# Step assignment of the first GNN layer's four pipeline stages in the software-pipelined schedule

A Trainium2 kernel in raw Bass, reviewed for correctness before it was run.

## The reference

~~~python
import numpy as np
import jax
import jax.numpy as jnp
def _softmax(x, axis=-1):
    return jax.nn.softmax(x, axis=axis)
def _gelu(x):
    return jax.nn.gelu(x, approximate=True)
def _silu(x):
    return jax.nn.silu(x)
def _sigmoid(x):
    return jax.nn.sigmoid(x)
def _layernorm(x, axis=-1, eps=1e-05):
    m = jnp.mean(x, axis=axis, keepdims=True)
    v = jnp.var(x, axis=axis, keepdims=True)
    return (x - m) / jnp.sqrt(v + eps)
def _scatter_add(tgt, idx, src, axis=0):
    return tgt.at[idx].add(src)
def _segment_sum(src, seg, n):
    return jax.ops.segment_sum(src, seg, n)
kernel_name = 'mk_adj_preln_d2_adj_r2_726514'
def setup_inputs(seed: int=0):
    np.random.seed(seed)
    _w = jnp.asarray
    def _rec_inputs():
        import jax
        import jax.numpy as jnp
        _gk = jax.random.key(seed)
        x = 7.22e-05 + 1 * jax.random.normal(jax.random.fold_in(_gk, 1), (128, 128, 256), jnp.float32)
        _w = (1.0 + jnp.arange(128, dtype=jnp.float32)) ** (-0.5)
        _w = _w / _w.mean()
        _pij = jnp.clip(0.03125 * _w[:, None] * _w[None, :], 0.0, 1.0)
        _a = jax.random.uniform(jax.random.fold_in(_gk, 2), (128, 128, 128)) < _pij
        adj = _a.astype(jnp.int32)
        return (x, adj)
    x, adj = _rec_inputs()
    def _L0_gnn_setup():
        import jax, jax.numpy as jnp
        import numpy as np
        ALPHA = 0.2
        NEG_INF = -1000000000.0
        key = jax.random.key(seed)
        k1, k2, k3, k4 = jax.random.split(key, 4)
        B, N, IN, OUT = (8, 1024, 256, 32)
        graph_input = jax.random.normal(k1, (B, N, IN), dtype=jnp.float32)
        adj = jax.random.randint(k2, (B, N, N), 0, 2, dtype=jnp.int32)
        W_fc = jax.random.normal(k3, (OUT, IN), dtype=jnp.float32) * (1.0 / np.sqrt(IN))
        W_attn = jax.random.normal(k4, (1, 2 * OUT), dtype=jnp.float32) * (1.0 / np.sqrt(2 * OUT))
        return {'graph_input': graph_input, 'adj': adj, 'W_fc': W_fc, 'W_attn': W_attn}
    _L0_gnn_all = _L0_gnn_setup()
    _L0_gnn_in = {k: v for k, v in _L0_gnn_all.items() if k in ('W_fc', 'W_attn')}
    del _L0_gnn_all
    def _L1_gnn_setup():
        import jax, jax.numpy as jnp
        import numpy as np
        L = 3
        D = 256
        B, N = (8, 512)
        EPS = 1e-05
        def layernorm(x, gamma, beta):
            mu = jnp.mean(x, axis=-1, keepdims=True)
            var = jnp.var(x, axis=-1, keepdims=True)
            return (x - mu) * jax.lax.rsqrt(var + EPS) * gamma + beta
        key = jax.random.key(seed)
        ks = jax.random.split(key, 12)
        s = 1.0 / np.sqrt(D)
        node_features = jax.random.normal(ks[0], (B, N, D), dtype=jnp.float32)
        adjacency_matrix = jax.random.randint(ks[1], (B, N, N), 0, 2, dtype=jnp.int32)
        return {'node_features': node_features, 'adjacency_matrix': adjacency_matrix, 'attn_w': jax.random.normal(ks[2], (L, 2 * D), dtype=jnp.float32) * (1.0 / np.sqrt(2 * D)), 'attn_b': jax.random.normal(ks[3], (L,), dtype=jnp.float32) * 0.01, 'W1': jax.random.normal(ks[4], (L, D, 4 * D), dtype=jnp.float32) * s, 'b1': jnp.zeros((L, 4 * D), dtype=jnp.float32), 'W2': jax.random.normal(ks[5], (L, 4 * D, D), dtype=jnp.float32) * (1.0 / np.sqrt(4 * D)), 'b2': jnp.zeros((L, D), dtype=jnp.float32), 'g1': jnp.ones((L, D), dtype=jnp.float32), 'beta1': jnp.zeros((L, D), dtype=jnp.float32), 'g2': jnp.ones((L, D), dtype=jnp.float32), 'beta2': jnp.zeros((L, D), dtype=jnp.float32)}
    _L1_gnn_all = _L1_gnn_setup()
    _L1_gnn_in = {k: v for k, v in _L1_gnn_all.items() if k in ('attn_w', 'attn_b', 'W1', 'b1', 'W2', 'b2', 'g1', 'beta1', 'g2', 'beta2')}
    del _L1_gnn_all
    return {'x': x, 'adj': adj, 'L0_gnn_W_fc': _L0_gnn_in['W_fc'], 'L0_gnn_W_attn': _L0_gnn_in['W_attn'], 'L1_gnn_attn_w': _L1_gnn_in['attn_w'], 'L1_gnn_attn_b': _L1_gnn_in['attn_b'], 'L1_gnn_W1': _L1_gnn_in['W1'], 'L1_gnn_b1': _L1_gnn_in['b1'], 'L1_gnn_W2': _L1_gnn_in['W2'], 'L1_gnn_b2': _L1_gnn_in['b2'], 'L1_gnn_g1': _L1_gnn_in['g1'], 'L1_gnn_beta1': _L1_gnn_in['beta1'], 'L1_gnn_g2': _L1_gnn_in['g2'], 'L1_gnn_beta2': _L1_gnn_in['beta2']}
def reference(x, adj, L0_gnn_W_fc, L0_gnn_W_attn, L1_gnn_attn_w, L1_gnn_attn_b, L1_gnn_W1, L1_gnn_b1, L1_gnn_W2, L1_gnn_b2, L1_gnn_g1, L1_gnn_beta1, L1_gnn_g2, L1_gnn_beta2):
    import jax
    import jax.numpy as jnp
    def _L0_gnn_ref(graph_input, adj, W_fc, W_attn):
        import jax, jax.numpy as jnp
        import numpy as np
        ALPHA = 0.2
        NEG_INF = -1000000000.0
        h = jnp.einsum('bni,oi->bno', graph_input, W_fc)
        out_dim = W_fc.shape[0]
        a1 = W_attn[0, :out_dim]
        a2 = W_attn[0, out_dim:]
        f1 = jnp.einsum('bno,o->bn', h, a1)
        f2 = jnp.einsum('bno,o->bn', h, a2)
        scores = jax.nn.leaky_relu(f1[:, :, None] + f2[:, None, :], negative_slope=ALPHA)
        scores = jnp.where(adj == 0, NEG_INF, scores)
        attn = jax.nn.softmax(scores, axis=2)
        h_prime = jnp.einsum('bnm,bmi->bni', attn, graph_input)
        return jax.nn.elu(h_prime)
    def _L1_gnn_ref(node_features, adjacency_matrix, attn_w, attn_b, W1, b1, W2, b2, g1, beta1, g2, beta2):
        import jax, jax.numpy as jnp
        import numpy as np
        L = 3
        D = 256
        B, N = (8, 512)
        EPS = 1e-05
        def layernorm(x, gamma, beta):
            mu = jnp.mean(x, axis=-1, keepdims=True)
            var = jnp.var(x, axis=-1, keepdims=True)
            return (x - mu) * jax.lax.rsqrt(var + EPS) * gamma + beta
        n = adjacency_matrix.shape[-1]
        mask = adjacency_matrix.astype(jnp.float32) + jnp.eye(n, dtype=jnp.float32) > 0
        x = node_features
        d = x.shape[-1]
        for l in range(attn_w.shape[0]):
            si = x @ attn_w[l, :d]
            sj = x @ attn_w[l, d:]
            scores = si[:, :, None] + sj[:, None, :] + attn_b[l]
            scores = jnp.where(scores >= 0, scores, 0.2 * scores)
            scores = jnp.where(mask, scores, -jnp.inf)
            attn = jax.nn.softmax(scores, axis=-1)
            agg = jnp.einsum('bij,bjd->bid', attn, x)
            h = layernorm(x + agg, g1[l], beta1[l])
            ff = jax.nn.gelu(h @ W1[l] + b1[l], approximate=False) @ W2[l] + b2[l]
            x = layernorm(h + ff, g2[l], beta2[l])
        return x
    h = jnp.maximum(_layernorm(x, axis=-1), 0.0)
    x = x + _L0_gnn_ref(h, adj, L0_gnn_W_fc, L0_gnn_W_attn)
    h = jnp.maximum(_layernorm(x, axis=-1), 0.0)
    x = x + _L1_gnn_ref(h, adj, L1_gnn_attn_w, L1_gnn_attn_b, L1_gnn_W1, L1_gnn_b1, L1_gnn_W2, L1_gnn_b2, L1_gnn_g1, L1_gnn_beta1, L1_gnn_g2, L1_gnn_beta2)
    return x
_drawn_inputs = setup_inputs
def setup_inputs(seed=0):
    import zlib
    import numpy as np
    out = dict(_drawn_inputs(seed))
    spreads = {'L1_gnn_b1': (0.0, 0.1),
     'L1_gnn_b2': (0.0, 0.1),
     'L1_gnn_g1': (1.0, 0.2),
     'L1_gnn_beta1': (0.0, 0.1),
     'L1_gnn_g2': (1.0, 0.2),
     'L1_gnn_beta2': (0.0, 0.1)}
    factors = {'L1_gnn_attn_b': 64.0}
    for name, (base, spread) in spreads.items():
        noise = np.random.default_rng([zlib.crc32(name.encode()), seed]).standard_normal(out[name].shape)
        drawn = base * np.exp(spread * noise) if base else spread * noise
        out[name] = jnp.asarray(drawn.astype(out[name].dtype))
    for name, factor in factors.items():
        out[name] = (out[name] * factor).astype(out[name].dtype)
    return out
~~~

## The kernel before

This version passed the check below.

Parts that the change does not touch are left out, as marked.

~~~python
from contextlib import ExitStack
import concourse.bass as bass
from concourse import mybir
ALU = mybir.AluOpType
ACT = mybir.ActivationFunctionType
AX = mybir.AxisListType.X
F32 = mybir.dt.float32
F32R = mybir.dt.float32r
BF16 = mybir.dt.bfloat16
I32 = mybir.dt.int32
P = 128
T = 4
EPS = 1e-5
SLOPE = 0.2
BIG = 2.0 ** 100
class Step:
    def __init__(self, s, off=0, off0=0):
        self.s, self.off, self.off0 = s, off, off0
    def nth(self, unit, per=1, j=None):
        return unit * per + (per if j is None else j) + self.off * per
    def nth0(self, group, per=1, j=None):
        return group * per + (per if j is None else j) + self.off0 * per
def build(nc, x, adj, w_fc, w_attn0, attn_w, attn_b, w1, b1, w2, b2, g1, beta1, g2, beta2, out):
    B, N, D = x.shape
    L = w1.shape[0]
    F = w1.shape[2]
    O = w_fc.shape[0]
    K1 = D // P
    C = F // P
    G = B // T
    CH = 8
    PER = L * CH
    FILL = 7
    U = L * G
    assert N == P and K1 == 2 and C == 8 and L == 3 and G % CH == 0
    def layer(n):
        return n % PER // CH
    def group(n):
        return n // PER * CH + n % CH
    x_u = x.rearrange("(g t) n d -> g n t d", t=T)
    adj_u = adj.rearrange("(g t) n m -> g n t m", t=T)
    out_u = out.rearrange("(g t) n d -> g n t d", t=T)
    xs_u = nc.dram_tensor("x_scratch", (L * G, P, T, D), F32, kind="Internal").ap()
    r_u = nc.dram_tensor("r_scratch", (G, P, T, D), F32, kind="Internal").ap()
    m_u = nc.dram_tensor("m_scratch", (G, P, T, P // 2), I32, kind="Internal").ap()
    ctx = ExitStack()
    with ctx:
        def sb(name, shape, dt=F32):
            return ctx.enter_context(nc.sbuf_tensor(name, shape, dt))
        def sem(name):
            return ctx.enter_context(nc.semaphore(name))
        w1_hi = sb("w1_hi", [P, L, K1, F], F32R)
        w1_lo = sb("w1_lo", [P, L, K1, F], F32R)
        w2_hi = sb("w2_hi", [P, L, C, D], F32R)
        w2_lo = sb("w2_lo", [P, L, C, D], F32R)
        b1_eff = sb("b1_eff", [P, L, C])
        g1_row = sb("g1_row", [P, L, D])
        bb_row = sb("bb_row", [P, L, D])
        g2_row = sb("g2_row", [P, L, D])
        beta2_row = sb("beta2_row", [P, L, D])
        aw_row = sb("aw_row", [P, L, 2 * D])
        ab_col = sb("ab_col", [P, L])
        g1_col = sb("g1_col", [P, L, K1])
        beta1_col = sb("beta1_col", [P, L, K1])
        b1_col = sb("b1_col", [P, L, C])
        a_col = sb("a_col", [O, 2])
        v_row = sb("v_row", [P, 2, D])
        ident = sb("ident", [P, P])
        ident_b = sb("ident_b", [P, P], BF16)
        eye_i = sb("eye_i", [P, P], I32)
        neg_half = sb("neg_half", [P, T])
        spare = sb("spare", [P, 2 + T])
        xb = [sb(f"xb{i}", [P, T, D]) for i in range(2)]
        hb = [sb(f"hb{i}", [P, T, D]) for i in range(2)]
        zt_hi = sb("zt_hi", [P, K1, T * P], F32R)
        zt_lo = sb("zt_lo", [P, K1, T * P], F32R)
        g_hi = sb("g_hi", [P, C, T * P], F32R)
        g_lo = sb("g_lo", [P, C, T * P], F32R)
        e1 = sb("e1", [P, T, P])
        et = sb("et", [P, T, P])
        wfc = et[0:O, :, :].rearrange("p t m -> p (t m)")[:, 0:D]
        ub = sb("ub", [P, T, D])
        vb = sb("vb", [P, T, D])
        xo = sb("xo", [P, T, D])
        adj_i = sb("adj_i", [P, T, P], I32)
        m1 = [sb(f"m1_{i}", [P, T, P], BF16) for i in range(2)]
        m_new = sb("m_new", [P, T, P], BF16)
        dots = [sb(f"dots_{i}", [P, 2, T]) for i in range(2)]
        junk = ub
        small = sb("small", [P, 4, T])
        cc = sb("cc", [P, 2, T])
        rsum = sb("rsum", [P, T])
        rinv = sb("rinv", [P, T])
        st1 = sb("st1", [P, T, 6])
        mv1 = sb("mv1", [P, T, 2])
        ve1 = sb("ve1", [P, T])
        rs1 = sb("rs1", [P, T])
        st2 = sb("st2", [P, T, 6])
        mv2 = sb("mv2", [P, T, 2])
        ve2 = sb("ve2", [P, T])
        rs2 = sb("rs2", [P, T])
        nm2 = sb("nm2", [P, T])
        xin = [sb(f"xin{i}", [P, T, D]) for i in range(2)]
        h0 = [sb(f"h0_{i}", [P, T, D]) for i in range(2)]
        elu_r = sb("elu_r", [P, T, D])
        et0 = sb("et0", [P, T, P])
        e0 = sb("e0", [P, T, P])
        m0 = sb("m0", [P, T, P], BF16)
        dots0 = sb("dots0", [P, 2, T])
        small0 = sb("small0", [P, 4, T])
        cc0 = sb("cc0", [P, 2, T])
        rsum0 = sb("rsum0", [P, T])
        rinv0 = sb("rinv0", [P, T])
        st3 = sb("st3", [P, T, 6])
        mv3 = sb("mv3", [P, T, 2])
        ve3 = sb("ve3", [P, T])
        rs3 = sb("rs3", [P, T])
        nm3 = sb("nm3", [P, T])
        st4 = sb("st4", [P, T, 6])
        mv4 = sb("mv4", [P, T, 2])
        ve4 = sb("ve4", [P, T])
        rs4 = sb("rs4", [P, T])
        nm4 = sb("nm4", [P, T])
        HC = C // 2
        raw1 = [xb, [ub, vb]]
        raw2 = [hb, [xo, elu_r]]
        bank = [ctx.enter_context(nc.psum_tensor(f"bank{i}", [P, 512], F32)) for i in range(4)]
        ps_y = bank[2:4]
        turn = [0, 2, 3, 1, 2, 0, 3, 1]
        ps_s = ctx.enter_context(nc.psum_tensor("ps_s", [P, T * P], F32))
        ps_s0 = ctx.enter_context(nc.psum_tensor("ps_s0", [P, T * P], F32))
        ps_u = [ctx.enter_context(nc.psum_tensor(f"ps_u{i}", [P, 512], F32)) for i in range(2)]
        const_in = sem("const_in")
        rows_in = sem("rows_in")
        w_in = [sem(f"w_in{l}") for l in range(L)]
        zeroed = sem("zeroed")
        ident_ready = sem("ident_ready")
        b1_ps = sem("b1_ps")
        v_ps = sem("v_ps")
        pro = sem("pro")
        w_hi_ready = sem("w_hi_ready")
        w_ready = sem("w_ready")
        b1_ready = sem("b1_ready")
        adj_in = sem("adj_in")
        x_in = sem("x_in")
        y_out = sem("y_out")
        r_in = sem("r_in")
        m_in = sem("m_in")
        m_out = sem("m_out")
        h_out = sem("h_out")
        xin_in = sem("xin_in")
        xr_in = sem("xr_in")
        r_out = sem("r_out")
        masks_sum = sem("masks_sum")
        masks_ready = sem("masks_ready")
        dots_ready = sem("dots_ready")
        scores_ready = sem("scores_ready")
        max_steps = sem("max_steps")
        cc_ready = sem("cc_ready")
        e12_ready = sem("e12_ready")
        e_ready = sem("e_ready")
        rinv_ready = sem("rinv_ready")
        et_ps = sem("et_ps")
        et_ready = sem("et_ready")
        agg_done = sem("agg_done")
        u_done = sem("u_done")
        st1_ready = sem("st1_ready")
        mv1_ready = sem("mv1_ready")
        ve1_ready = sem("ve1_ready")
        rs1_ready = sem("rs1_ready")
        z_ready = sem("z_ready")
        h_scaled = sem("h_scaled")
        h_ready = sem("h_ready")
        zt_ps = sem("zt_ps")
        zt_hi_ready = sem("zt_hi_ready")
        zt_lo_ready = sem("zt_lo_ready")
        ff1_done = sem("ff1_done")
        g_hi_ready = sem("g_hi_ready")
        gelu_done = sem("gelu_done")
        g_lo_ready = sem("g_lo_ready")
        ff2_done = sem("ff2_done")
        v_done = sem("v_done")
        st2_ready = sem("st2_ready")
        mv2_ready = sem("mv2_ready")
        ve2_ready = sem("ve2_ready")
        rs2_ready = sem("rs2_ready")
        nm2_ready = sem("nm2_ready")
        z2_ready = sem("z2_ready")
        xo_scaled = sem("xo_scaled")
        xo_shifted = sem("xo_shifted")
        xo_ready = sem("xo_ready")
        masks0_ready = sem("masks0_ready")
        dots0_ready = sem("dots0_ready")
        scores0_ready = sem("scores0_ready")
        max0_steps = sem("max0_steps")
        cc0_ready = sem("cc0_ready")
        e12_0_ready = sem("e12_0_ready")
        e0_ready = sem("e0_ready")
        rinv0_ready = sem("rinv0_ready")
        et0_ps = sem("et0_ps")
        et0_ready = sem("et0_ready")
        agg0_done = sem("agg0_done")
        elu_parts = sem("elu_parts")
        elu_sum = sem("elu_sum")
        x1_ready = sem("x1_ready")
        st3_ready = sem("st3_ready")
        mv3_ready = sem("mv3_ready")
        ve3_ready = sem("ve3_ready")
        rs3_ready = sem("rs3_ready")
        nm3_ready = sem("nm3_ready")
        x_made = sem("x_made")
        st4_ready = sem("st4_ready")
        mv4_ready = sem("mv4_ready")
        ve4_ready = sem("ve4_ready")
        rs4_ready = sem("rs4_ready")
        nm4_ready = sem("nm4_ready")
        h0_ready = sem("h0_ready")
        def live(u):
            return 0 <= u < U
        def early_step(v):
            return v - FILL if v < CH else 2 + L * (v - CH)
        stage_of = {early_step(v) + j: {} for v in range(G) for j in range(4)}
        for v in range(G):
            for j in range(4):
                stage_of[early_step(v) + j][j] = v
        def early(s):
            return stage_of.get(s, {}).get(0)
        def middle(s):
            return stage_of.get(s, {}).get(1)
        def late(s):
            return stage_of.get(s, {}).get(2)
        def end(s):
            return stage_of.get(s, {}).get(3)
        XO_IDLE = 5
        def ahead(v):
            return v > CH
        def only_middle(s):
            return middle(s) is not None and early(s) is None and late(s) is None
        def residual_x(v):
            return xin[1] if v < CH else xin[0]
        def made(v):
            return xo if v < XO_IDLE else xin[1] if v < CH else h0[v % 2]
        def low_done(eng, st, s, c):
            eng.wait_ge(g_lo_ready, st.nth(s, C, c + 1))
        def pick(units, st, u):
            if isinstance(st.off, int):
                return units[u]
            return units[bass.ds(st.off0 + u, 1)].rearrange("o n t d -> (o n) t d")
        def steps(eng, body, rest, s_rest):
            for s in range(-FILL, PER):
                if s == s_rest:
                    rest()
                body(Step(s))
            n = G // CH - 2
            with eng.Fori(0, n) as i:
                i = nc.s_assert_within(i, 0, n - 1, skip_runtime_bounds_check_because="the loop ends before n")
                for s in range(PER, 2 * PER):
                    body(Step(s, i * PER, i * CH))
            for s in range(U - PER, U + 2):
                body(Step(s))
        def by_graph(eng, dst, src, other, op):
            for t in range(T):
                ins = eng.tensor_tensor(dst[:, t, :], src[:, t, :], other(t), op)
            return ins
        def affine(eng, st, u):
            l = layer(u)
            last = l == L - 1
            eng.wait_ge(z2_ready, st.nth(u))
            by_graph(eng, xo, xo, lambda t: g2_row[:, l, :], ALU.mult).then_inc(xo_scaled, 1)
            eng.wait_ge(xo_scaled, st.nth(u))
            by_graph(eng, xo, xo, lambda t: beta2_row[:, l, :], ALU.add).then_inc(xo_shifted if last else xo_ready, 1)
        def residual(eng, st, u):
            if layer(u) == L - 1:
                eng.wait_ge(xo_shifted, st.nth0(group(u)))
                eng.wait_ge(r_in, 16 * st.nth0(group(u)))
                by_graph(eng, xo, xo, lambda t: xin[1][:, t, :], ALU.add).then_inc(xo_ready, 1)
        block = ctx.enter_context(nc.Block())
        @block.sync
        def _(sp):
            def spread(v):
                return v.partition_broadcast(P)
            sp.dma_start(a_col[:, :], w_attn0.rearrange("o (h k) -> k (o h)", h=2),
                         allow_slow_non_contiguous=True).then_inc(const_in, 16)
            sp.dma_start(wfc, w_fc).then_inc(const_in, 16)
            sp.dma_start(beta1_col[:, :, :], beta1.rearrange("l (k p) -> p l k", p=P),
                         allow_slow_non_contiguous=True).then_inc(const_in, 16)
            sp.dma_start(g1_col[:, :, :], g1.rearrange("l (k p) -> p l k", p=P),
                         allow_slow_non_contiguous=True).then_inc(const_in, 16)
            sp.dma_start(b1_col[:, :, :], b1.rearrange("l (c p) -> p l c", p=P),
                         allow_slow_non_contiguous=True).then_inc(const_in, 16)
            def raw_weights(l):
                if l >= 2:
                    sp.wait_ge(w_hi_ready, 2 * K1 * (l - 1))
                    sp.wait_ge(w_ready, 2 * K1 * (l - 1))
                    sp.wait_ge(b1_ps, l - 1)
                for k in range(K1):
                    sp.dma_start(raw1[l % 2][k].rearrange("p t d -> p (t d)"),
                                 w1[l, k * P:(k + 1) * P, :]).then_inc(w_in[l], 16)
                    sp.dma_start(raw2[l % 2][k][:, :, :], w2[l].rearrange("(c p) d -> p c d", p=P)[
                        :, k * HC:(k + 1) * HC, :]).then_inc(w_in[l], 16)
            def rest():
                raw_weights(2)
                sp.wait_ge(w_ready, 2 * K1 * 2)
                sp.wait_ge(w_hi_ready, 2 * K1 * 2)
                sp.dma_start(xo[:, 0:L, :], spread(b2)).then_inc(rows_in, 16)
                sp.dma_start(bb_row[:, :, :], spread(beta1)).then_inc(rows_in, 16)
                sp.dma_start(aw_row[:, :, :], spread(attn_w)).then_inc(rows_in, 16)
                sp.dma_start(ab_col[:, :], spread(attn_b)).then_inc(rows_in, 16)
                sp.dma_start(g1_row[:, :, :], spread(g1)).then_inc(rows_in, 16)
                sp.dma_start(g2_row[:, :, :], spread(g2)).then_inc(rows_in, 16)
                sp.dma_start(beta2_row[:, :, :], spread(beta2)).then_inc(rows_in, 16)
            raw_weights(0)
            raw_weights(1)
            def body(st):
                s = st.s
                v0, v1, v2, v3 = early(s), middle(s), late(s), end(s)
                if v3 is not None and v3 < CH:
                    sp.wait_ge(x1_ready, st.nth0(v3))
                    sp.dma_start(pick(r_u, st, v3), elu_r[:, :, :]).then_inc(r_out, 16)
                if v0 is not None and not ahead(v0):
                    if v0:
                        sp.wait_ge(h0_ready, st.nth0(v0 - 1))
                    sp.dma_start(xin[0][:, :, :], pick(x_u, st, v0)).then_inc(xin_in, 16)
                if v2 is not None and v2 <= XO_IDLE:
                    if v2:
                        sp.wait_ge(x1_ready, st.nth0(v2 - 1))
                    sp.dma_start(xin[1][:, :, :], pick(x_u, st, v2)).then_inc(xr_in, 16)
                if s == -3:
                    sp.wait_ge(w_hi_ready, 2 * K1 * L)
                    sp.wait_ge(w_ready, 2 * K1 * L)
                    sp.wait_ge(b1_ps, L)
                if live(s + 3):
                    if live(s + 2):
                        sp.wait_ge(scores_ready, st.nth(s + 2))
                    sp.dma_start(m1[(s + 3) % 2][:, :, :].bitcast(I32), pick(m_u, st, group(s + 3))).then_inc(m_in, 16)
                    if layer(s + 3) == 0 and (group(s + 3) < CH or group(s + 3) == G - 1):
                        sp.wait_ge(h_out, 16 * st.nth0(group(s + 3)))
                    if live(s + 1):
                        sp.wait_ge(u_done, st.nth(s + 1))
                    sp.dma_start(xb[(s + 3) % 2][:, :, :],
                                 pick(xs_u, st, layer(s + 3) * G + group(s + 3))).then_inc(x_in, 16)
                if live(s - 2):
                    if s >= PER and live(s + 4) and layer(s + 4) == 0 and group(s + 4) % CH == CH - 1:
                        sp.wait_ge(h_out, 16 * st.nth0(group(s + 4)))
                    sp.wait_ge(xo_ready, st.nth(s - 2))
                    l, g = layer(s - 2), group(s - 2)
                    dst = pick(out_u, st, g) if l == L - 1 else pick(xs_u, st, (l + 1) * G + g)
                    sp.dma_start(dst, xo[:, :, :]).then_inc(y_out, 16)
                if live(s - 1) and layer(s - 1) == L - 1:
                    sp.dma_start(xin[1][:, :, :], pick(r_u, st, group(s - 1))).then_inc(r_in, 16)
                if v0 is not None:
                    if v0:
                        sp.wait_ge(masks0_ready, st.nth0(v0 - 1))
                        sp.wait_ge(masks_sum, st.nth0(v0 - 1))
                    sp.dma_start(adj_i[:, :, :], pick(adj_u, st, v0)).then_inc(adj_in, 16)
                if v3 is not None:
                    sp.wait_ge(r_out, 16 * st.nth0(v3))
                    sp.wait_ge(m_out, 16 * st.nth0(v3))
                    sp.wait_ge(x_made, st.nth0(v3))
                    sp.dma_start(pick(xs_u, st, v3), made(v3)[:, :, :]).then_inc(h_out, 16)
                if v2 is not None and XO_IDLE < v2 < CH:
                    sp.wait_ge(h_out, 16 * st.nth0(v2 - 1))
                    sp.dma_start(xin[1][:, :, :], pick(x_u, st, v2)).then_inc(xr_in, 16)
                if v1 is not None:
                    sp.wait_ge(masks_ready, st.nth0(v1))
                    sp.dma_start(pick(m_u, st, v1), m_new[:, :, :].bitcast(I32)).then_inc(m_out, 16)
                if v2 is not None and v2 >= CH:
                    sp.wait_ge(x1_ready, st.nth0(v2))
                    sp.dma_start(pick(r_u, st, v2), elu_r[:, :, :]).then_inc(r_out, 16)
                v = early(s + 1)
                if v is not None and ahead(v):
                    sp.dma_start(xin[0][:, :, :], pick(x_u, st, v)).then_inc(xin_in, 16)
            steps(sp, body, rest, -FILL + 1)
            sp.wait_ge(y_out, 16 * U)
            sp.wait_ge(r_out, 16 * G)
            sp.wait_ge(h_out, 16 * G)
            sp.wait_ge(m_out, 16 * G)
        @block.tensor
        def _(pe):
            pe.wait_ge(const_in, 16 * 5)
            for j in range(2):
                mm = pe.matmul(ps_s[:, j * D:(j + 1) * D], a_col[:, j:j + 1].to_broadcast((O, P)), wfc,
                               start=True, stop=True)
            mm.then_inc(v_ps, 1)
            def bias_shift(l):
                pe.wait_ge(w_in[l], 16 * 2 * K1)
                if l == 2:
                    pe.wait_ge(b1_ready, 1)
                for c in range(C):
                    for k in range(K1):
                        mm = pe.matmul(bank[0][:, l * C + c:l * C + c + 1],
                                       raw1[l % 2][k].rearrange("p t d -> p (t d)")[:, c * P:(c + 1) * P],
                                       beta1_col[:, l, k:k + 1], start=(k == 0), stop=(k == K1 - 1))
                mm.then_inc(b1_ps, 1)
            bias_shift(0)
            bias_shift(1)
            pe.wait_ge(ident_ready, 2)
            def score_rows(scores, mask, dot, done):
                for t in range(T):
                    pe.matmul(scores[:, t * P:(t + 1) * P], dot[:, 1, t:t + 1].to_broadcast((P, P)), ident[:, :],
                              is_transpose=True, start=(t == 0), stop=True, skip_group_check=True)
                pe.matmul(scores[:, :], ident_b[:, :], mask.rearrange("p t m -> p (t m)"),
                          start=False, stop=True, skip_group_check=True).then_inc(done, 1)
            def turn_weights(dst, e, done):
                for t in range(T):
                    mm = pe.transpose(dst[:, t * P:(t + 1) * P], e[:, t, :], ident[:, :])
                mm.then_inc(done, 1)
            def aggregate(weights, rows, done):
                for t in range(T):
                    pe.matmul(ps_u[t // 2][:, t % 2 * D:(t % 2 + 1) * D], weights[:, t, :], rows[:, t, :],
                              start=True, stop=True).then_inc(done, 1)
            def body(st):
                s = st.s
                v1, v2 = middle(s), late(s)
                l = layer(s)
                def hidden(c):
                    if not live(s):
                        return
                    if s == c == 0:
                        pe.wait_ge(w_hi_ready, 2 * K1 * L)
                        pe.wait_ge(w_ready, 2 * K1 * L)
                        pe.wait_ge(b1_ready, 2)
                    if c == 0:
                        pe.wait_ge(zt_hi_ready, st.nth(s, K1))
                        pe.wait_ge(zt_lo_ready, st.nth(s))
# ... lines 426 to 436 left out
                def second(r):
                    if not live(s):
                        return
                    if r in (0, 2):
                        low_done(pe, st, s, 4 + turn[4:].index(2 + r // 2))
# ... lines 442 to 499 left out
        def _(act):
# ... lines 501 to 512 left out
            def exps(e, scores, cols):
                for t in range(T):
                    src = scores[:, t * P:(t + 1) * P]
                    act.activation(e[:, t, :], src, ACT.Exp, bias=cols[:, 0, t:t + 1])
                    a = act.activation(src, src, ACT.Exp, bias=cols[:, 1, t:t + 1], scale=SLOPE)
                return a
            def normed(dst, src, rs, nm, function):
                for t in range(T):
                    a = act.activation(dst[:, t, :], src[:, t, :], function, bias=nm[:, t:t + 1], scale=rs[:, t:t + 1])
                return a
            def body(st):
                s = st.s
# ... lines 525 to 531 left out
                if live(s):
                    for c in range(C):
# ... lines 534 to 539 left out
                        if c == 1:
                            turned0()
                else:
                    turned0()
                if live(s + 1):
# ... lines 545 to 555 left out
                if v0 is not None:
                    act.wait_ge(nm4_ready, st.nth0(v0))
                    if v0 >= 2:
                        act.wait_ge(agg0_done, st.nth0(v0 - 2, T))
                    if v0 >= CH + 2:
                        act.wait_ge(h_out, 16 * st.nth0(v0 - 2))
                    normed(h0[v0 % 2], xin[0], rs4, nm4, ACT.Relu).then_inc(h0_ready, 1)
                if live(s - 1):
                    act.wait_ge(nm2_ready, st.nth(s - 1))
                    if live(s - 2):
                        act.wait_ge(y_out, 16 * st.nth(s - 2))
                    else:
                        act.wait_ge(h_out, 16 * XO_IDLE)
                    normed(xo, vb, rs2, nm2, ACT.Identity).then_inc(z2_ready, 1)
# ... lines 570 to 595 left out
        def _(dve):
# ... lines 597 to 629 left out
            def branch_biases(nth, u, scores, sm, dot, cols, per_head, steps_sem, ready):
                dve.tensor_reduce(sm[:, 0, :], scores.rearrange("p (t m) -> p t m", t=T), AX, ALU.max)
                if per_head is None:
                    dve.tensor_copy(sm[:, 1, :], dot[:, 0, :]).then_inc(steps_sem, 1)
                else:
                    dve.tensor_scalar(sm[:, 1, :], dot[:, 0, :], per_head, None, ALU.add).then_inc(steps_sem, 1)
                dve.wait_ge(steps_sem, nth(u, 3, 1))
# ... lines 637 to 675 left out
            def body(st):
# ... lines 677 to 808 left out
                if v2 is not None:
# ... lines 810 to 815 left out
                    dve.wait_ge(elu_sum, st.nth0(v2))
                    if v2 < CH:
                        dve.wait_ge(xr_in, 16 * st.nth0(v2))
                    dve.scalar_tensor_tensor(out=elu_r.rearrange("p t d -> p (t d)"),
# ... lines 820 to 892 left out
_INS = ["x", "adj", "L0_gnn_W_fc", "L0_gnn_W_attn", "L1_gnn_attn_w", "L1_gnn_attn_b", "L1_gnn_W1", "L1_gnn_b1",
        "L1_gnn_W2", "L1_gnn_b2", "L1_gnn_g1", "L1_gnn_beta1", "L1_gnn_g2", "L1_gnn_beta2"]
def kernel(**inputs):
# ... lines 896 to 901 left out
    for name in _INS:
        a = np.ascontiguousarray(inputs[name])
        arrays[f"in_{name}"] = a
        args.append(nc.dram_tensor(f"in_{name}", a.shape, mb.dt.from_np(a.dtype), kind="ExternalInput").ap())
    out = nc.dram_tensor("out", inputs["x"].shape, mb.dt.float32, kind="ExternalOutput").ap()
    build(nc, *args, out)
    r = run_bass_kernel_spmd(nc, [arrays], core_ids=[0])
    return r.results[0]["out"]
~~~

## The change

The first GNN layer's work for a group of four graphs is cut into four stages (early, middle, late, end) that run beside the steps of the second GNN. For groups from `CH` on, a group starts every third step, and its end stage used to fall on the step where the next group's early stage runs. The change introduces `stage_step` and puts that end stage one step later, beside the next group's middle stage, so that the load over the three steps is more even. Groups below `CH`, which fill the pipeline, keep their steps.

~~~diff
--- before.py
+++ after.py
@@ -218,12 +218,14 @@
         def live(u):
             return 0 <= u < U
         def early_step(v):
             return v - FILL if v < CH else 2 + L * (v - CH)
-        stage_of = {early_step(v) + j: {} for v in range(G) for j in range(4)}
+        def stage_step(v, j):
+            return early_step(v) + (j if v < CH or j < 3 else 4)
+        stage_of = {stage_step(v, j): {} for v in range(G) for j in range(4)}
         for v in range(G):
             for j in range(4):
-                stage_of[early_step(v) + j][j] = v
+                stage_of[stage_step(v, j)][j] = v
         def early(s):
             return stage_of.get(s, {}).get(0)
         def middle(s):
             return stage_of.get(s, {}).get(1)
~~~

## The check

The check is the build for the chip, then a run in the instruction-level simulator with its race detector on. The run must end, and the outputs must be finite and agree with the reference within bounds. The ways it can end:

A. it passes
B. a data race: two accesses to the same memory (SBUF, PSUM or DRAM) that nothing orders, a PSUM bank conflict among them
C. a semaphore race: a wait that different increments can meet, or an increment or clear that is not ordered with a wait and can change what the wait sees
D. deadlock or hang: instructions wait on each other for ever, whether the build finds the cycle, the simulator stops, or the run times out
E. NaN or inf turns up in an output or on the way
F. wrong values: finite, but they differ from the reference by more than the check allows
G. a read of memory that was never written or still holds another tile's data, or an access out of bounds
H. the build refuses the kernel: no space, an operand or instruction that the hardware rules do not allow, or a check of the builder such as low-precision accumulation
I. the chip stops the program with an error

## The review, before the run

Sizes: B = 128 and T = 4 give G = 32, with CH = 8, PER = 24, U = 96. For v >= 8, `early_step(v)` is 2 + 3(v − 8). The end stage moves from steps 5, 8, …, 74 to steps 6, 9, …, 75.

**Coverage of the trips.** The prologue (−7..23) now runs ends 0..13. The two loop trips run 14..21 and, with `off0` = 8, 22..29. The tail (72..97) runs 30 and 31. Each end runs exactly once, the pattern repeats every 24 steps, and no two groups share a (step, stage) pair. Safe.

**`h0[v % 2]`.** `made(v)` is this buffer for v >= 8, and the `h_out` DMA reads it. The next writer is early(v+2), six steps after early(v), behind `act.wait_ge(h_out, 16 * st.nth0(v0 - 2))`. The end is now at +4, still earlier. Safe.

**`elu_r` and the third set of statistics.** They must now live until step +4. The late stage of v+1 is at +5, so program order still puts the end first. The waits on those buffers are in lines not shown, but they count groups rather than steps. Probably safe.

**`xin[0]`.** The prefetch for v+1 follows `sp.wait_ge(x1_ready, st.nth0(v2))` in the late step and does not depend on the end. Safe.

**`m_scratch` and `r_scratch`.** The end block waits on `m_out` and `r_out`. Group 15's mask load is at step 28 and its end at step 27. Its `r_in` load is at step 48. Safe on distance.

**`x_scratch` and `h_out`.** This place deserves the least trust, because the new step comes very close to the consumer. Unit 31 is layer 0 of group 15, and its `xb` load is at step 28. The wait that protects it is hoisted one step, into the store block:

`if s >= PER and live(s + 4) and layer(s + 4) == 0 and group(s + 4) % CH == CH - 1:`
`sp.wait_ge(h_out, 16 * st.nth0(group(s + 4)))`

It fires when s + 4 = 31, that is at s = 27: `layer(31)` = 7 // 8 = 0 and `group(31)` = 8 + 7 = 15. On the first loop trip `off0` = 0, so the wait asks for 16 × 16 = 256.

Before the change, end(15) was at 23 + 3 = 26, so its DMA had been issued one step earlier. Now end(15) is at 23 + 4 = 27, the same step. Inside the sync `body`, the wait stands in the `live(s - 2)` block. The DMA that raises the semaphore comes later, in `if v3 is not None:`, with `.then_inc(h_out, 16)`.

By that point only ends 0..14 have been issued, the last at step 24, so `h_out` can reach 15 × 16 = 240. The DMA that would bring 256 is behind the wait in the same instruction stream. Every end's `h_out` DMA is issued in this sync body, and the closing `sp.wait_ge(h_out, 16 * G)` fits exactly one per group.

SP therefore stops for ever at step 27 of the first trip. It no longer stores `xo` or loads `xb`, masks and adjacency, so the other engines stop behind their own waits. Step 51 (group 23) and step 75 (group 31) have the same shape.

**Earlier failures.** The prologue cannot meet this wait because of `s >= PER`. Group 7 uses the other wait, at step 4, and its end is at step 3. Group 14's end moves from step 23 to step 24, and ACT still waits for it at early(16), step 26, before unit 30's load at step 27. No race appears before the stop. Operands, shapes and numerics are unchanged.

Chances: A 3%, B 3%, C 1%, D 91%, E 0.5%, F 0.5%, G 0.5%, H 0.3%, I 0.2%.

Forecast: D

## The result

The version deadlocked.

~~~text
DeadlockException: Deadlock detected!
simulate(): machine quiescent with 17 timeline(s) still parked — deadlock:
  core 0 I-18333: parked on SemWait { wait: SyncWait { sync_type: semaphore, id: 115, ant_name: Some("y_out"), wait_mode: sem_ge_reg, wait_value: None, wait_reg: Some("Activation_tmp_18330") }, receive_overhead_ns: 8 }
  core 0 I-18334: parked on DeviceAcquire { device: Engine { engine: Activation, component: WAIT_STAGE }, role: OTHER, parts: DeviceParts { mask: 65535, mode: 0 } }
  core 0 I-18335: parked on DeviceAcquire { device: Engine { engine: Activation, component: WAIT_STAGE }, role: OTHER, parts: DeviceParts { mask: 65535, mode: 0 } }
  core 0 I-18336: parked on DeviceAcquire { device: Engine { engine: Activation, component: WAIT_STAGE }, role: OTHER, parts: DeviceParts { mask: 65535, mode: 0 } }
  core 0 I-18339: parked on DeviceAcquire { device: Engine { engine: Activation, component: WAIT_STAGE }, role: OTHER, parts: DeviceParts { mask: 65535, mode: 0 } }
  core 0 I-25908: parked on SemWait { wait: SyncWait { sync_type: semaphore, id: 157, ant_name: Some("z2_ready"), wait_mode: sem_ge_reg, wait_value: None, wait_reg: Some("DVE_tmp_25197") }, receive_overhead_ns: 11 }
  core 0 I-32748: parked on SemWait { wait: SyncWait { sync_type: semaphore, id: 157, ant_name: Some("z2_ready"), wait_mode: sem_ge_reg, wait_value: None, wait_reg: Some("Pool_tmp_32638") }, receive_overhead_ns: 35 }
  core 0 I-32749: parked on DeviceAcquire { device: Engine { engine: Pool, component: WAIT_STAGE }, role: OTHER, parts: DeviceParts { mask: 65535, mode: 0 } }
  core 0 I-32750: parked on DeviceAcquire { device: Engine { engine: Pool, component: WAIT_STAGE }, role: OTHER, parts: DeviceParts { mask: 65535, mode: 0 } }
  core 0 I-32751: parked on DeviceAcquire { device: Engine { engine: Pool, component: WAIT_STAGE }, role: OTHER, parts: DeviceParts { mask: 65535, mode: 0 } }
  core 0 I-32753: parked on DeviceAcquire { device: Engine { engine: Pool, component: WAIT_STAGE }, role: OTHER, parts: DeviceParts { mask: 65535, mode: 0 } }
  core 0 I-32754: parked on DeviceAcquire { device: Engine { engine: Pool, component: WAIT_STAGE }, role: OTHER, parts: DeviceParts { mask: 65535, mode: 0 } }
  core 0 I-32755: parked on DeviceAcquire { device: Engine { engine: Pool, component: WAIT_STAGE }, role: OTHER, parts: DeviceParts { mask: 65535, mode: 0 } }
  core 0 I-32756: parked on DeviceAcquire { device: Engine { engine: Pool, component: WAIT_STAGE }, role: OTHER, parts: DeviceParts { mask: 65535, mode: 0 } }
[cut]
~~~

## The repair

A later version passed the same check. Against the failing version:

~~~diff
--- before.py
+++ after.py
@@ -329,27 +329,25 @@
                     sp.dma_start(xin[1][:, :, :], pick(x_u, st, v2)).then_inc(xr_in, 16)
                 if s == -3:
                     sp.wait_ge(w_hi_ready, 2 * K1 * L)
                     sp.wait_ge(w_ready, 2 * K1 * L)
                     sp.wait_ge(b1_ps, L)
                 if live(s + 3):
                     if live(s + 2):
                         sp.wait_ge(scores_ready, st.nth(s + 2))
                     sp.dma_start(m1[(s + 3) % 2][:, :, :].bitcast(I32), pick(m_u, st, group(s + 3))).then_inc(m_in, 16)
-                    if layer(s + 3) == 0 and (group(s + 3) < CH or group(s + 3) == G - 1):
+                    if layer(s + 3) == 0:
                         sp.wait_ge(h_out, 16 * st.nth0(group(s + 3)))
                     if live(s + 1):
                         sp.wait_ge(u_done, st.nth(s + 1))
                     sp.dma_start(xb[(s + 3) % 2][:, :, :],
                                  pick(xs_u, st, layer(s + 3) * G + group(s + 3))).then_inc(x_in, 16)
                 if live(s - 2):
-                    if s >= PER and live(s + 4) and layer(s + 4) == 0 and group(s + 4) % CH == CH - 1:
-                        sp.wait_ge(h_out, 16 * st.nth0(group(s + 4)))
                     sp.wait_ge(xo_ready, st.nth(s - 2))
                     l, g = layer(s - 2), group(s - 2)
                     dst = pick(out_u, st, g) if l == L - 1 else pick(xs_u, st, (l + 1) * G + g)
                     sp.dma_start(dst, xo[:, :, :]).then_inc(y_out, 16)
                 if live(s - 1) and layer(s - 1) == L - 1:
                     sp.dma_start(xin[1][:, :, :], pick(r_u, st, group(s - 1))).then_inc(r_in, 16)
                 if v0 is not None:
                     if v0:
                         sp.wait_ge(masks0_ready, st.nth0(v0 - 1))
~~~

## Which parts matter

Each of these was run through the same check:

- only the part of the repair at lines 338 to 338 (from `if layer(s + 3) == 0 and (group(s + 3) < CH or group(s + 3) == G - 1):`) of the failing version: deadlocked, as before
- only the part of the repair at lines 345 to 346 (from `if s >= PER and live(s + 4) and layer(s + 4) == 0 and group(s + 4) % C`) of the failing version: failed with a data race ("RaceCondition: Single-core race (core 0) / READ(x_scratch) without proper synchronization with prior op WRITE(x_scratch) that updates h_out to 256, but this READ only waited on h_out >= 240. Both are SDMA packets (numbered per (queue, engine) ring, over the whole run, in the order their producers registered them): prior is packets on HWDGE queue of SP (qSPDynamicHW) engines 0,1,2,3,4,5,6,7,8,9,10,11,12,13,14,15 (#209 on engine 0); current is packets on HWDGE queue of SP (qSPDynamicHW) engines 0,1,2,3,4,5,6,7,8,9,10,11,12,13,14,15 (#212 on engine 0): same")

## Why

**The fault.** The change moves the end stage of every group from 8 on one step later. A wait in the sync engine's `body` depended on the old step, and now precedes, in the same instruction stream, the DMA that satisfies it.

**Code order at s = 27, first loop trip (`off0` = 0).** end(15) is now at 2 + 3·7 + 4 = 27; it was at 26. In the sync `body` the waiter comes first, in the `if live(s - 2):` block:

`if s >= PER and live(s + 4) and layer(s + 4) == 0 and group(s + 4) % CH == CH - 1:`
`sp.wait_ge(h_out, 16 * st.nth0(group(s + 4)))`

Here s + 4 = 31, `layer(31)` = 7 // 8 = 0 and `group(31)` = 8 + 7 = 15. The wait asks for 16 · 16 = 256.

The holder comes later in the same body, under `if v3 is not None:`, where the DMA of `made(v3)` ends in `.then_inc(h_out, 16)`. The last end before it is end(14), at step 24, so `h_out` stands at 15 · 16 = 240 at most. SP waits for an increment that only its own later instruction can start.

Before the change, the DMA of end(15) was issued in body(26), so the wait in body(27) could be met.

**How the message comes about.** The same block holds the `xo` store of unit 25, which raises `y_out`. SP stops before it.

ACT's line `act.wait_ge(y_out, 16 * st.nth(s - 2))` then cannot pass, and it stands before the `normed(xo, ...)` that raises `z2_ready`. This fits ACT parked on `y_out`, with DVE and Pool parked on `z2_ready`. Those engines are victims. SP's own parked wait is not in the printed part of the list, and the wait values sit in registers, so the step of each parked engine comes from counting.

**The repair.** It has two parts, and the part runs show that both are needed.

- Widening the condition at the load to `if layer(s + 3) == 0:`, alone, still deadlocked. The early wait was still there.
- Removing the early wait, alone, got past that point but raced on `x_scratch`. The write brings `h_out` to 256, and the read had waited only for 240. These are the numbers of groups 15 and 14. The load of unit 31 is at s = 28, and the old condition skips it, because 15 is neither below `CH` nor equal to `G - 1`.

Together they move the wait to body(28), ahead of the `xb` load it protects (only the `u_done` wait stands between) and after body(27) has issued the end(15) DMA. At the tail, unit 79 (group 31) is loaded at s = 76 and end(31) is at 75, so the same order holds. This is a cure: the read stays ordered behind the write, and the wait can be met.

**What is not settled.** The repair also adds the wait for the first seven groups of each eight from group 8 on. The race run names only the write that reaches 256. Whether a narrower condition, such as `group(s + 3) % CH == CH - 1` beside the old terms, would be enough was not run. The 240 fits ACT's `act.wait_ge(h_out, 16 * st.nth0(v0 - 2))` at early(16), inherited by SP through later waits. That chain is a reading of the code, since some lines are left out.

## On a chip

Yes: it would hang, because SP would wait for a semaphore value that only a DMA later in its own stream can bring. This rests on the code and on the Trainium skill's page "DMA: Bandwidth & Descriptors", which says that a wait is served on the issuing sequencer before dispatch; the page "Debugging Trainium Hangs" of the Trainium skill lists unsatisfiable semaphore waits as a cause of hangs. No chip run is shown.

## The review in hindsight

The review was right, in letter and in cause. The step that decided it was to take the hoisted wait on `h_out` with its step, put the new step of end(15) beside it, and then read the order inside one `body`: "Now end(15) is at 23 + 4 = 27, the same step." Equal step numbers settle nothing until the order of the blocks in the body is read, and the review did read it. Its numbers 240 and 256 turned up again in the race message of the part run.

One step was looser. For `m_scratch` it wrote "Safe on distance", with the end at step 27 and the mask load at step 28. What orders the write of `m_scratch`, issued in the middle stage, before that load in the printed code is `sp.wait_ge(m_out, 16 * st.nth0(v3))` in the end block of body(27), ahead of the load in body(28) on the same engine. Distance in steps orders nothing, and one step is little distance. The conclusion stands through the wait, which the review had mentioned just before.

## What to carry to other kernels

When a stage of a software pipeline moves to another step, list every wait that counts that stage's increments, including waits placed a step ahead of their consumer. Where wait and increment come from one engine and now fall on the same step, compare their positions inside the body: a wait for a value that only a later instruction of the same stream can bring can never pass. Dropping such a wait may not be enough, since its consumer may have no other order, as the race in the part run shows; where the consumer follows the producing instruction, move the wait between the two.
